# Numbering of the layer-norm statistics slots across the GNN layers and the pre-FFN norm

A Trainium2 kernel in raw Bass, reviewed for correctness before it was run.

## The reference

~~~python
import numpy as np
import jax
import jax.numpy as jnp
def _softmax(x, axis=-1):
    return jax.nn.softmax(x, axis=axis)
def _gelu(x):
    return jax.nn.gelu(x, approximate=True)
def _silu(x):
    return jax.nn.silu(x)
def _sigmoid(x):
    return jax.nn.sigmoid(x)
def _layernorm(x, axis=-1, eps=1e-05):
    m = jnp.mean(x, axis=axis, keepdims=True)
    v = jnp.var(x, axis=axis, keepdims=True)
    return (x - m) / jnp.sqrt(v + eps)
def _scatter_add(tgt, idx, src, axis=0):
    return tgt.at[idx].add(src)
def _segment_sum(src, seg, n):
    return jax.ops.segment_sum(src, seg, n)
kernel_name = 'mk_gps_d1_gnn_r32_5451c4'
def setup_inputs(seed: int=0):
    np.random.seed(seed)
    _w = jnp.asarray
    def _rec_inputs():
        import jax
        import jax.numpy as jnp
        _gk = jax.random.key(seed)
        x = -6.415e-05 + 1 * jax.random.normal(jax.random.fold_in(_gk, 1), (625, 512), jnp.float32)
        _s = jax.random.randint(jax.random.fold_in(_gk, 2), (5000,), 0, 625, jnp.int32)
        _d = jax.random.randint(jax.random.fold_in(_gk, 3), (5000,), 0, 625, jnp.int32)
        _loop = jnp.arange(625, dtype=jnp.int32)
        src = jnp.concatenate([_s, _d, _loop])
        dst = jnp.concatenate([_d, _s, _loop])
        _o = jnp.argsort(dst, stable=True)
        src = src[_o]
        dst = dst[_o]
        return (x, src, dst)
    x, src, dst = _rec_inputs()
    def _L0_gnn_setup():
        import jax, jax.numpy as jnp
        import numpy as np
        N_NODES = 625
        N_EDGES = 10000
        D_IN = 512
        D_HID = 512
        EPS = 1e-05
        def _xavier(key, shape):
            fan_in, fan_out = (shape[1], shape[0])
            limit = np.sqrt(6.0 / (fan_in + fan_out)).astype(np.float32)
            return jax.random.uniform(key, shape, jnp.float32, -limit, limit)
        def _sage_conv(h, src, dst, Wl, bl, Wr):
            msg = h[src]
            s = jax.ops.segment_sum(msg, dst, num_segments=N_NODES)
            cnt = jax.ops.segment_sum(jnp.ones((src.shape[0], 1), h.dtype), dst, num_segments=N_NODES)
            agg = s / jnp.maximum(cnt, 1.0)
            return agg @ Wl.T + bl + h @ Wr.T
        def _layer_norm(h, g, b):
            mu = jnp.mean(h, axis=-1, keepdims=True)
            var = jnp.mean((h - mu) ** 2, axis=-1, keepdims=True)
            return (h - mu) * jax.lax.rsqrt(var + EPS) * g + b
        def _prelu(h, a):
            return jnp.where(h >= 0, h, a * h)
        key = jax.random.key(seed)
        ks = jax.random.split(key, 16)
        x = jax.random.normal(ks[0], (N_NODES, D_IN), jnp.float32)
        edge_index = jax.random.randint(ks[1], (2, N_EDGES), 0, N_NODES, jnp.int64)
        dims = [(D_IN, D_HID), (D_HID, D_HID), (D_HID, D_HID)]
        inp = {'x': x, 'edge_index': edge_index}
        for i, (din, dout) in enumerate(dims):
            inp[f'Wl{i}'] = _xavier(ks[2 + 3 * i], (dout, din))
            inp[f'bl{i}'] = jnp.zeros((dout,), jnp.float32)
            inp[f'Wr{i}'] = _xavier(ks[3 + 3 * i], (dout, din))
            inp[f'g{i}'] = jnp.ones((dout,), jnp.float32)
            inp[f'b{i}'] = jnp.zeros((dout,), jnp.float32)
        inp['a_prelu'] = jnp.full((1,), 0.25, jnp.float32)
        return inp
    _L0_gnn_all = _L0_gnn_setup()
    _L0_gnn_in = {k: v for k, v in _L0_gnn_all.items() if k in ('Wl0', 'bl0', 'Wr0', 'g0', 'b0', 'Wl1', 'bl1', 'Wr1', 'g1', 'b1', 'Wl2', 'bl2', 'Wr2', 'g2', 'b2', 'a_prelu')}
    del _L0_gnn_all
    def _L0_mix_setup():
        import jax, jax.numpy as jnp
        import numpy as np
        DIM = 512
        H = 8
        C = 64
        HID = H * C
        NMEM = H
        def _rmsnorm_seq(x, w):
            n = jnp.sqrt(jnp.sum(x * x, axis=2, keepdims=True))
            return x / jnp.maximum(n, 1e-12) * w * jnp.asarray(DIM ** 0.5, x.dtype)
        key = jax.random.key(seed)
        ks = jax.random.split(key, 7)
        b, n = (4, 128)
        x = jax.random.normal(ks[0], (b, n, DIM), dtype=jnp.float32)
        norm_w = jnp.ones((1, 1, DIM), dtype=jnp.float32)
        w_qkv = jax.random.normal(ks[1], (DIM, 3 * HID), dtype=jnp.float32) / np.sqrt(DIM)
        mem_kv = jax.random.normal(ks[2], (2, H, C, NMEM), dtype=jnp.float32)
        w_out = jax.random.normal(ks[3], (HID, DIM), dtype=jnp.float32) / np.sqrt(HID)
        b_out = jax.random.normal(ks[4], (DIM,), dtype=jnp.float32) * 0.01
        out_norm_w = jnp.ones((1, 1, DIM), dtype=jnp.float32)
        return {'x': x, 'norm_w': norm_w, 'w_qkv': w_qkv, 'mem_kv': mem_kv, 'w_out': w_out, 'b_out': b_out, 'out_norm_w': out_norm_w}
    _L0_mix_all = _L0_mix_setup()
    _L0_mix_in = {k: v for k, v in _L0_mix_all.items() if k in ('norm_w', 'w_qkv', 'mem_kv', 'w_out', 'b_out', 'out_norm_w')}
    del _L0_mix_all
    def _L0_ffn_setup():
        import jax, jax.numpy as jnp
        import numpy as np
        B, T, D = (4, 512, 512)
        N = 128
        key = jax.random.key(seed)
        ks = jax.random.split(key, 6)
        x = jax.random.normal(ks[0], (B, T, D), dtype=jnp.float32)
        positions = jax.random.normal(ks[1], (N, D), dtype=jnp.float32) * 0.1
        scales = jnp.ones((N,), dtype=jnp.float32) * 10.0
        value_weight = jax.random.normal(ks[2], (N, D, D), dtype=jnp.float32) * 0.02
        out_W = jax.random.normal(ks[3], (D, D), dtype=jnp.float32) * (1.0 / np.sqrt(D))
        out_b = jax.random.normal(ks[4], (D,), dtype=jnp.float32) * 0.01
        return {'x': x, 'positions': positions, 'scales': scales, 'value_weight': value_weight, 'out_W': out_W, 'out_b': out_b}
    _L0_ffn_all = _L0_ffn_setup()
    _L0_ffn_in = {k: v for k, v in _L0_ffn_all.items() if k in ('positions', 'scales', 'value_weight', 'out_W', 'out_b')}
    del _L0_ffn_all
    return {'x': x, 'src': src, 'dst': dst, 'L0_gnn_Wl0': _L0_gnn_in['Wl0'], 'L0_gnn_bl0': _L0_gnn_in['bl0'], 'L0_gnn_Wr0': _L0_gnn_in['Wr0'], 'L0_gnn_g0': _L0_gnn_in['g0'], 'L0_gnn_b0': _L0_gnn_in['b0'], 'L0_gnn_Wl1': _L0_gnn_in['Wl1'], 'L0_gnn_bl1': _L0_gnn_in['bl1'], 'L0_gnn_Wr1': _L0_gnn_in['Wr1'], 'L0_gnn_g1': _L0_gnn_in['g1'], 'L0_gnn_b1': _L0_gnn_in['b1'], 'L0_gnn_Wl2': _L0_gnn_in['Wl2'], 'L0_gnn_bl2': _L0_gnn_in['bl2'], 'L0_gnn_Wr2': _L0_gnn_in['Wr2'], 'L0_gnn_g2': _L0_gnn_in['g2'], 'L0_gnn_b2': _L0_gnn_in['b2'], 'L0_gnn_a_prelu': _L0_gnn_in['a_prelu'], 'L0_mix_norm_w': _L0_mix_in['norm_w'], 'L0_mix_w_qkv': _L0_mix_in['w_qkv'], 'L0_mix_mem_kv': _L0_mix_in['mem_kv'], 'L0_mix_w_out': _L0_mix_in['w_out'], 'L0_mix_b_out': _L0_mix_in['b_out'], 'L0_mix_out_norm_w': _L0_mix_in['out_norm_w'], 'L0_ffn_positions': _L0_ffn_in['positions'], 'L0_ffn_scales': _L0_ffn_in['scales'], 'L0_ffn_value_weight': _L0_ffn_in['value_weight'], 'L0_ffn_out_W': _L0_ffn_in['out_W'], 'L0_ffn_out_b': _L0_ffn_in['out_b']}
def reference(x, src, dst, L0_gnn_Wl0, L0_gnn_bl0, L0_gnn_Wr0, L0_gnn_g0, L0_gnn_b0, L0_gnn_Wl1, L0_gnn_bl1, L0_gnn_Wr1, L0_gnn_g1, L0_gnn_b1, L0_gnn_Wl2, L0_gnn_bl2, L0_gnn_Wr2, L0_gnn_g2, L0_gnn_b2, L0_gnn_a_prelu, L0_mix_norm_w, L0_mix_w_qkv, L0_mix_mem_kv, L0_mix_w_out, L0_mix_b_out, L0_mix_out_norm_w, L0_ffn_positions, L0_ffn_scales, L0_ffn_value_weight, L0_ffn_out_W, L0_ffn_out_b):
    import jax
    import jax.numpy as jnp
    def _L0_gnn_ref(x, edge_index, Wl0, bl0, Wr0, g0, b0, Wl1, bl1, Wr1, g1, b1, Wl2, bl2, Wr2, g2, b2, a_prelu):
        import jax, jax.numpy as jnp
        import numpy as np
        N_NODES = 625
        N_EDGES = 10000
        D_IN = 512
        D_HID = 512
        EPS = 1e-05
        def _xavier(key, shape):
            fan_in, fan_out = (shape[1], shape[0])
            limit = np.sqrt(6.0 / (fan_in + fan_out)).astype(np.float32)
            return jax.random.uniform(key, shape, jnp.float32, -limit, limit)
        def _sage_conv(h, src, dst, Wl, bl, Wr):
            msg = h[src]
            s = jax.ops.segment_sum(msg, dst, num_segments=N_NODES)
            cnt = jax.ops.segment_sum(jnp.ones((src.shape[0], 1), h.dtype), dst, num_segments=N_NODES)
            agg = s / jnp.maximum(cnt, 1.0)
            return agg @ Wl.T + bl + h @ Wr.T
        def _layer_norm(h, g, b):
            mu = jnp.mean(h, axis=-1, keepdims=True)
            var = jnp.mean((h - mu) ** 2, axis=-1, keepdims=True)
            return (h - mu) * jax.lax.rsqrt(var + EPS) * g + b
        def _prelu(h, a):
            return jnp.where(h >= 0, h, a * h)
        src, dst = (edge_index[0], edge_index[1])
        params = [(Wl0, bl0, Wr0, g0, b0), (Wl1, bl1, Wr1, g1, b1), (Wl2, bl2, Wr2, g2, b2)]
        h = x
        residual = 0.0
        for Wl, bl, Wr, g, b in params:
            h = residual + _sage_conv(h, src, dst, Wl, bl, Wr)
            h = _layer_norm(h, g, b)
            h = _prelu(h, a_prelu)
            residual = h
        return h
    def _L0_mix_ref(x, norm_w, w_qkv, mem_kv, w_out, b_out, out_norm_w):
        import jax, jax.numpy as jnp
        import numpy as np
        DIM = 512
        H = 8
        C = 64
        HID = H * C
        NMEM = H
        def _rmsnorm_seq(x, w):
            n = jnp.sqrt(jnp.sum(x * x, axis=2, keepdims=True))
            return x / jnp.maximum(n, 1e-12) * w * jnp.asarray(DIM ** 0.5, x.dtype)
        b, n, _ = x.shape
        scale = jnp.asarray(C ** (-0.5), x.dtype)
        xn = _rmsnorm_seq(x, norm_w)
        qkv = xn @ w_qkv
        q, k, v = jnp.split(qkv, 3, axis=2)
        def to_heads(t):
            return t.reshape(b, n, H, C).transpose(0, 2, 3, 1)
        q, k, v = map(to_heads, (q, k, v))
        mk = jnp.broadcast_to(mem_kv[0], (b, H, C, NMEM))
        mv = jnp.broadcast_to(mem_kv[1], (b, H, C, NMEM))
        k = jnp.concatenate([mk, k], axis=-1)
        v = jnp.concatenate([mv, v], axis=-1)
        q = jax.nn.softmax(q, axis=-2) * scale
        k = jax.nn.softmax(k, axis=-1)
        context = jnp.einsum('bhdn,bhen->bhde', k, v)
        out = jnp.einsum('bhde,bhdn->bhen', context, q)
        out = out.transpose(0, 3, 1, 2).reshape(b, n, HID)
        out = out @ w_out + b_out
        return _rmsnorm_seq(out, out_norm_w)
    def _L0_ffn_ref(x, positions, scales, value_weight, out_W, out_b):
        import jax, jax.numpy as jnp
        import numpy as np
        B, T, D = (4, 512, 512)
        N = 128
        diff = x[:, :, None, :] - positions[None, None, :, :]
        distances = jnp.linalg.norm(diff, axis=-1)
        interactions = scales / (distances + 0.1)
        attn = jax.nn.softmax(interactions, axis=-1)
        out = jnp.einsum('btn,btd,nde->bte', attn, x, value_weight)
        return out @ out_W.T + out_b
    edge_index = jnp.stack([src, dst])
    xn = _layernorm(x, axis=-1)
    x = x + _L0_gnn_ref(xn, edge_index, L0_gnn_Wl0, L0_gnn_bl0, L0_gnn_Wr0, L0_gnn_g0, L0_gnn_b0, L0_gnn_Wl1, L0_gnn_bl1, L0_gnn_Wr1, L0_gnn_g1, L0_gnn_b1, L0_gnn_Wl2, L0_gnn_bl2, L0_gnn_Wr2, L0_gnn_g2, L0_gnn_b2, L0_gnn_a_prelu) + _L0_mix_ref(xn[None], L0_mix_norm_w, L0_mix_w_qkv, L0_mix_mem_kv, L0_mix_w_out, L0_mix_b_out, L0_mix_out_norm_w)[0]
    x = x + _L0_ffn_ref(_layernorm(x, axis=-1)[None], L0_ffn_positions, L0_ffn_scales, L0_ffn_value_weight, L0_ffn_out_W, L0_ffn_out_b)[0]
    return x
_drawn_inputs = setup_inputs
def setup_inputs(seed=0):
    import zlib
    import numpy as np
    out = dict(_drawn_inputs(seed))
    spreads = {'L0_gnn_bl0': (0.0, 0.1),
     'L0_gnn_g0': (1.0, 0.2),
     'L0_gnn_b0': (0.0, 0.1),
     'L0_gnn_bl1': (0.0, 0.1),
     'L0_gnn_g1': (1.0, 0.2),
     'L0_gnn_b1': (0.0, 0.1),
     'L0_gnn_bl2': (0.0, 0.1),
     'L0_gnn_g2': (1.0, 0.2),
     'L0_gnn_b2': (0.0, 0.1),
     'L0_mix_norm_w': (1.0, 0.2),
     'L0_mix_out_norm_w': (1.0, 0.2),
     'L0_ffn_scales': (10.0, 0.6)}
    factors = {'L0_ffn_positions': 8.0, 'L0_ffn_out_b': 8.0}
    for name, (base, spread) in spreads.items():
        noise = np.random.default_rng([zlib.crc32(name.encode()), seed]).standard_normal(out[name].shape)
        drawn = base * np.exp(spread * noise) if base else spread * noise
        out[name] = jnp.asarray(drawn.astype(out[name].dtype))
    for name, factor in factors.items():
        out[name] = (out[name] * factor).astype(out[name].dtype)
    return out
~~~

## The kernel before

This version deadlocked:

~~~text
DeadlockException: Deadlock detected!
simulate(): machine quiescent with 19 timeline(s) still parked — deadlock:
  core 0 I-1580: parked on SemWait { wait: SyncWait { sync_type: semaphore, id: 126, ant_name: Some("std_ready"), wait_mode: sem_ge_imm, wait_value: Some(21), wait_reg: None }, receive_overhead_ns: 7 }
  core 0 I-1582: parked on DeviceAcquire { device: Engine { engine: DVE, component: WAIT_STAGE }, role: OTHER, parts: DeviceParts { mask: 65535, mode: 0 } }
  core 0 I-1584: parked on DeviceAcquire { device: Engine { engine: DVE, component: WAIT_STAGE }, role: OTHER, parts: DeviceParts { mask: 65535, mode: 0 } }
  core 0 I-3566: parked on SemWait { wait: SyncWait { sync_type: semaphore, id: 147, ant_name: Some("x2n_ready"), wait_mode: sem_ge_imm, wait_value: Some(1), wait_reg: None }, receive_overhead_ns: 12 }
  core 0 I-4163: parked on SemWait { wait: SyncWait { sync_type: semaphore, id: 96, ant_name: Some("barrier_Pool_Activation_PE_DVE_SP_gather"), wait_mode: sem_ge_imm, wait_value: Some(4), wait_reg: None }, receive_overhead_ns: 8 }
  core 0 I-4166: parked on SemWait { wait: SyncWait { sync_type: semaphore, id: 113, ant_name: Some("stage_split"), wait_mode: sem_ge_reg, wait_value: None, wait_reg: Some("SP_tmp_109") }, receive_overhead_ns: 0 }
  core 0 I-521: parked on SemWait { wait: SyncWait { sync_type: semaphore, id: 125, ant_name: Some("var_ready"), wait_mode: sem_ge_imm, wait_value: Some(21), wait_reg: None }, receive_overhead_ns: 8 }
[cut]
~~~

Parts that the change does not touch are left out, as marked.

~~~python
from contextlib import ExitStack
import concourse.bass as bass
from concourse import mybir
F32 = mybir.dt.float32
F32R = mybir.dt.float32r
BF16 = mybir.dt.bfloat16
I16 = mybir.dt.int16
I32 = mybir.dt.int32
ALU = mybir.AluOpType
ACT = mybir.ActivationFunctionType
AX = mybir.AxisListType
def gps_kernel(nc, x, src, dst, gnn_w, gnn_rows, a_prelu, norm_w, w_qkv, mem_k, mem_v, w_out, b_out,
               out_norm_w, pos_t, scales, value_w, out_wt, out_b, out):
    NODES, D = x.shape
    TP = 125
    T = NODES // TP
    TW = TP + 1
    TT = T * TW
    SA = 3 * TW
    SB = TT - SA
    K = D // 128
    EDGES = src.shape[0]
    EC = EDGES // TP
    OHW = 128
    OHR = 5
    HEADS, C = 8, 64
    J = HEADS // 2
    NMEM = mem_v.shape[0]
    LAYERS = len(gnn_rows)
    EXPERTS = value_w.shape[0]
    U = 4
    LN_EPS = 1e-5
    RMS_EPS = 1e-12
    ROOT_D = float(D) ** 0.5
    Q_SCALE = float(C) ** -0.5
    stage_k, stage_v, stage_q, stage_o = range(4)
    def stage_r(l):
        return 4 + 2 * l
    def stage_l(l):
        return 5 + 2 * l
    PRE = 4 + 2 * LAYERS
    stage_out = PRE + EXPERTS
    kp = "(p k) n -> p k n"
    stage_src = {
        stage_k: w_qkv[:, D:2 * D].rearrange(kp, k=K),
        stage_v: w_qkv[:, 2 * D:3 * D].rearrange(kp, k=K),
        stage_q: w_qkv[:, 0:D].rearrange(kp, k=K),
        stage_o: w_out.rearrange("(j p) n -> p j n", p=128),
        stage_out: out_wt.rearrange(kp, k=K),
    }
    for l in range(LAYERS):
        stage_l_t, stage_r_t = gnn_w[l]
        stage_src[stage_r(l)] = stage_r_t.rearrange(kp, k=K)
        stage_src[stage_l(l)] = stage_l_t.rearrange(kp, k=K)
    def raw_slot(s):
        return s % 2 if s < PRE else (s - PRE) % U
    def raw_loads(s):
        if s < PRE:
            return s // 2 + 1
        return (PRE // 2 if raw_slot(s) < 2 else 0) + (s - PRE) // U + 1
    JOBS = [("xrT", i) for i in range(T)]
    for j in range(J):
        JOBS += [("kTa", j), ("kTb", j)]
    JOBS += [("v", i) for i in range(T)]
    JOBS += [("kN", i) for i in range(T)] + [("kM", 0)]
    JOBS += [("q", 0), ("q", 1), ("ctx", 0)] + [("q", i) for i in range(2, T)]
    JOBS += [("qT", i) for i in range(T)]
    for j in range(J):
        JOBS += [("oTa", j), ("oTb", j)]
    JOBS += [("mo", i) for i in range(T)] + [("p2", 0)]
    JOBS += [("hT", 0, i) for i in range(T)]
    for l in range(LAYERS):
        JOBS += [("sT", l, b) for b in range(K + K // 2)]
        if l > 0:
            JOBS += [("hT", l, T - 1)]
        nxt = [("hT", l + 1, i) if l + 1 < LAYERS else ("x2T", i) for i in range(T)]
        for i in range(T):
            JOBS += [("z", l, i)]
            if i >= 1:
                JOBS += [nxt[i - 1]]
    JOBS += [("d", 0), ("x2T", T - 1), ("d", 1)]
    NJ = len(JOBS)
    JOB = {name: n for n, name in enumerate(JOBS)}
    BANKS = 8
    BW = 512
    def after(*name):
        return JOB[name] + 1
    SPLIT = [n for n in JOBS if n[0] in ("xrT", "v", "kN", "qT", "oTa", "oTb", "hT", "sT", "x2T")]
    def hi_after(*name):
        return SPLIT.index(name) + 1
    def ln_index(group, i):
        return group * T + i
    NLN = (LAYERS + 2) * T
    ctx = ExitStack()
    with ctx:
        def sb(name, shape, dt=F32, stack=ctx):
            return stack.enter_context(nc.sbuf_tensor(name, shape, dt))
        def sem(name):
            return ctx.enter_context(nc.semaphore(name))
        ident = sb("ident", [128, 128])
        ones = sb("ones", [128, 128])
        iota = sb("iota", [128, T * OHW], I16)
        zeros = sb("zeros", [128, BW], BF16)
        src_i = sb("src_i", [TP, EC], I32)
        dst_i = sb("dst_i", [TP, EC], I32)
        src_f = sb("src_f", [TP, EC])
        dst_f = sb("dst_f", [TP, EC])
        work = sb("work", [128, OHR * 2 * T * OHW], BF16)
        onehot = work[:, :].rearrange("p (u s n) -> p u s n", u=OHR, s=2)
        workf = work[:, :].bitcast(F32)
        counts = workf.rearrange("p (t n) -> p t n", t=T)
        def scratch(n):
            return workf[:, n * BW:(n + 1) * BW]
        ctx_f = scratch(2).rearrange("p (j e) -> p j e", j=J)
        act_dump = scratch(3)
        pos_sq = scratch(4).rearrange("p (k n) -> p k n", k=K)
        recip_cnt = sb("recip_cnt", [128, TT])
        attn_t = sb("attn", [TP, T, EXPERTS])
        h = sb("h", [TP, T, D])
        xm_t = sb("xm", [128, T * BW])
        xm = xm_t[0:TP, :].rearrange("p (t n) -> p t n", t=T)
        k_exp = xm_t[:, 0:J * TT].rearrange("p (j n) -> p j n", j=J)
        R = [[sb(f"r{n}_{part}", [128, T * BW], F32R) for part in ("hi", "lo")] for n in range(3)]
        def cols(n):
            return [a[:, 0:K * TT].rearrange("p (k n) -> p k n", k=K) for a in R[n]]
        def rows(n):
            return [a[0:TP, :].rearrange("p (t n) -> p t n", t=T) for a in R[n]]
        xr_c, s_c, x2_c = cols(0), cols(0), cols(0)
        kn_r, q_c, h_r = rows(1), cols(1), rows(1)
        v_r, o_c, h_c = rows(2), cols(2), cols(2)
        acc_c = cols(1)
        pos_hl = [a[:, 0:K * EXPERTS].rearrange("p (k n) -> p k n", k=K) for a in R[2]]
        split_w = [[sb(f"w{n}_{part}", [128, K, D], F32R) for part in ("hi", "lo")] for n in range(2)]
        layer_rows = sb("layer_rows", [TP, 2, 3, D])
        b_out_row = sb("b_out_row", [TP, D])
        out_norm_row = sb("out_norm_row", [TP, D])
        out_b_row = sb("out_b_row", [TP, D])
        scales_row = sb("scales_row", [TP, EXPERTS])
        p2_row = sb("p2_row", [TP, EXPERTS])
        a_col = sb("a_col", [128, 1])
        nw_col = sb("nw_col", [128, K])
        memk = sb("memk", [128, J, NMEM])
        memk_exp = sb("memk_exp", [128, J, NMEM])
        memk_n = sb("memk_n", [NMEM, D])
        memv = sb("memv", [NMEM, D])
        pos = sb("pos", [128, K, EXPERTS])
        ctx_hl = [sb(f"ctx_{part}", [128, J, 128], F32R) for part in ("hi", "lo")]
        bn6 = sb("bn6", [TP, NLN, 6])
        mean_var = sb("mean_var", [TP, NLN, 2])
        ln_std = sb("ln_std", [TP, NLN])
        ln_rstd = sb("ln_rstd", [TP, NLN])
        xr_norm = sb("xr_norm", [TP, 3, T])
        mo_norm = sb("mo_norm", [TP, 3, T])
        k_max = sb("k_max", [128, J, 3])
        k_neg = sb("k_neg", [128, J])
        k_sum = sb("k_sum", [128, J, 3])
        k_rsum = sb("k_rsum", [128, J])
        q_max = sb("q_max", [TP, T, HEADS])
        q_sum = sb("q_sum", [TP, T, HEADS])
        x2_sq = sb("x2_sq", [TP, T])
        a_max = sb("a_max", [TP, T])
        a_sum = sb("a_sum", [TP, T])
        raw = [sb(f"raw{n}", [128, K, D]) for n in range(2)]
        graph = ExitStack()
        adj = [sb(f"adj_{part}", [TP, T, TT], F32R, graph) for part in ("hi", "lo")]
        graph.close()
        raw += [sb(f"raw{n}", [128, K, D]) for n in range(2, U)]
        psum = ctx.enter_context(nc.psum_tensor("psum", [128, BANKS * BW], F32))
        def bank_at(n):
            return psum[:, (n % BANKS) * BW:(n % BANKS + 1) * BW]
        def bank(*name):
            return bank_at(JOB[name])
        def transposed(b):
            return b[:, 0:K * TW].rearrange("p (k n) -> p k n", k=K)
        def expert_bank(t):
            return bank_at(NJ + t)
        count_psum = psum[0:TP, 0:T * T * OHW].rearrange("p (t n) -> p t n", t=T)
        colsum_a = psum[:, 7 * BW:7 * BW + SA]
        colsum_b = psum[:, 6 * BW + 256:6 * BW + 256 + SB]
        TAIL = [("aT", 0)]
        for i in range(1, T):
            TAIL += [("aT", i), ("fo", i - 1)]
        TAIL += [("fo", T - 1)]
        def tail_after(*name):
            return TAIL.index(name) + 1
        def tail_bank(*name):
            return bank_at(NJ + T + TAIL.index(name))
        edges_loaded = sem("edges_loaded")
        x_loaded = sem("x_loaded")
        x_again = sem("x_again")
        rows_loaded = sem("rows_loaded")
        layer_rows_loaded = [sem(f"layer_rows_loaded{n}") for n in range(2)]
        mem_loaded = sem("mem_loaded")
        pos_loaded = sem("pos_loaded")
        raw_loaded = [sem(f"raw_loaded{n}") for n in range(U)]
        stage_hi = sem("stage_hi")
        stage_split = sem("stage_split")
        iota_ready = sem("iota_ready")
        const_ready = sem("const_ready")
        pads_ready = sem("pads_ready")
        onehots_ready = sem("onehots_ready")
        onehots_used = sem("onehots_used")
        counted = sem("counted")
        counts_copied = sem("counts_copied")
        colsum_ready = sem("colsum_ready")
        adj_scaled = sem("adj_scaled")
        adj_hi = sem("adj_hi")
        adj_split = sem("adj_split")
        var_ready = sem("var_ready")
        std_ready = sem("std_ready")
        xn_ready = sem("xn_ready")
        xr_norm_ready = sem("xr_norm_ready")
        xr_ready = sem("xr_ready")
        bank_full = sem("bank_full")
        bank_free = sem("bank_free")
        hi_ready = sem("hi_ready")
        k_max_ready = sem("k_max_ready")
        k_exp_ready = sem("k_exp_ready")
        ctx_hi_ready = sem("ctx_hi_ready")
        ctx_split = sem("ctx_split")
        q_exp_ready = sem("q_exp_ready")
        q_ready = sem("q_ready")
        mo_norm_ready = sem("mo_norm_ready")
        h_ready = sem("h_ready")
        h_hi_ready = sem("h_hi_ready")
        h_split = sem("h_split")
        h_biased = sem("h_biased")
        pos_sq_ready = sem("pos_sq_ready")
        pos_hi_ready = sem("pos_hi_ready")
        pos_split = sem("pos_split")
        x2n_ready = sem("x2n_ready")
        x2_sq_ready = sem("x2_sq_ready")
        dist_sq_ready = sem("dist_sq_ready")
        dist_ready = sem("dist_ready")
        logits_ready = sem("logits_ready")
        exps_ready = sem("exps_ready")
        tile_full = sem("tile_full")
        tile_free = sem("tile_free")
        tail_full = sem("tail_full")
        tail_hi = sem("tail_hi")
        tail_free = sem("tail_free")
        out_ready = sem("out_ready")
        stored = sem("stored")
        dve_step = sem("dve_step")
        act_step = sem("act_step")
        pool_step = sem("pool_step")
        block = ctx.enter_context(nc.Block())
        @block.sync
        def _(sp):
            def load_stage(s):
                if s < PRE:
                    if s >= 2:
                        sp.wait_ge(stage_split, s - 1)
                elif s < PRE + 2:
                    sp.wait_ge(stage_split, s - 1)
                elif s < PRE + U:
                    sp.wait_ge(bank_full, after("sT", LAYERS - 1, K + K // 2 - 1))
                else:
                    sp.wait_ge(stage_split, s - U + 1)
                source = stage_src[s] if s in stage_src else value_w[s - PRE].rearrange(kp, k=K)
                sp.dma_start(raw[raw_slot(s)][:, :, :], source).then_inc(raw_loaded[raw_slot(s)], 16)
            sp.dma_start(src_i[:, :], src.rearrange("(p c) -> p c", p=TP)).then_inc(edges_loaded, 16)
            sp.dma_start(dst_i[:, :], dst.rearrange("(p c) -> p c", p=TP)).then_inc(edges_loaded, 16)
            sp.dma_start(h[:, :, :], x.rearrange("(t p) n -> p t n", p=TP)).then_inc(x_loaded, 16)
            load_stage(0)
            load_stage(1)
            sp.dma_start(nw_col[:, :], norm_w.rearrange("(p k) -> p k", k=K)).then_inc(mem_loaded, 16)
            sp.dma_start(memk[:, :, :], mem_k.rearrange("(j p) m -> p j m", p=128)).then_inc(mem_loaded, 16)
            sp.dma_start(memv[:, :], mem_v).then_inc(mem_loaded, 16)
            def row(dest, source, done):
                sp.dma_start(dest, source.partition_broadcast(TP)).then_inc(done, 16)
            row(b_out_row[:, :], b_out, rows_loaded)
            row(out_norm_row[:, :], out_norm_w, rows_loaded)
            row(out_b_row[:, :], out_b, rows_loaded)
            row(scales_row[:, :], scales, rows_loaded)
            sp.dma_start(a_col[:, :], a_prelu.partition_broadcast(128)).then_inc(rows_loaded, 16)
            for l in range(2):
                for n, source in enumerate(gnn_rows[l]):
                    row(layer_rows[:, l, n, :], source, layer_rows_loaded[l])
            sp.dma_start(pos[:, :, :], pos_t.rearrange(kp, k=K)).then_inc(pos_loaded, 16)
            load_stage(2)
            load_stage(3)
            sp.wait_ge(bank_full, after("qT", T - 1))
            sp.dma_start(xm, x.rearrange("(t p) n -> p t n", p=TP)).then_inc(x_again, 16)
            for s in range(4, 8):
                load_stage(s)
            for l in range(2, LAYERS):
                sp.wait_ge(h_ready, T * (l - 1))
                for n, source in enumerate(gnn_rows[l]):
                    row(layer_rows[:, l % 2, n, :], source, layer_rows_loaded[l % 2])
            for s in range(8, PRE + U):
                load_stage(s)
# ... lines 293 to 304 left out
        def _(pool):
# ... lines 306 to 318 left out
            for n in range(2):
                for a in R[n]:
                    pool.memset(a[:, :].bitcast(F32), 0.0).then_inc(pads_ready, 1)
            for l in range(1, LAYERS):
                pool.wait_ge(layer_rows_loaded[l % 2], 48 * (l // 2 + 1))
                for i in range(T):
# ... lines 325 to 329 left out
        def _(act):
# ... lines 331 to 422 left out
            def s_hi(l):
                for m in range(K):
                    hi_of(("sT", l, m), s_c[0][:, m, 0:SA], bank("sT", l, m)[:, 0:SA])
                for m in range(0, K, 2):
                    b = ("sT", l, K + m // 2)
                    hi_of(b, s_c[0][:, m:m + 2, SA:TT], bank(*b)[:, 0:2 * SB].rearrange("p (m n) -> p m n", m=2))
            for l in range(LAYERS):
                s_hi(l)
                if l > 0:
                    hi_of_tile(("hT", l, T - 1), T - 1, h_c)
                for i in range(T):
                    ln_std_of(ln_index(1 + l, i))
                    if l + 1 < LAYERS:
                        h_hi(l + 1, i)
                        if i >= 1:
                            hi_of_tile(("hT", l + 1, i - 1), i - 1, h_c)
                    else:
                        ln_std_of(ln_index(1 + LAYERS, i))
                        act.wait_ge(x2n_ready, i + 1)
                        act.activation(act_dump[0:TP, :], h[:, i, :], ACT.Square,
                                       accum_out=x2_sq[:, i:i + 1]).then_inc(x2_sq_ready, 1)
                        if i >= 1:
                            hi_of_tile(("x2T", i - 1), i - 1, x2_c)
                if l + 1 < LAYERS:
                    split_stage(stage_r(l + 1))
                    split_stage(stage_l(l + 1))
# ... lines 449 to 475 left out
        def _(dve):
# ... lines 477 to 656 left out
            def s_lo(l):
                for m in range(K):
                    lo_of(("sT", l, m), s_c, bank("sT", l, m)[:, 0:SA], lambda a: a[:, m, 0:SA])
                for m in range(0, K, 2):
                    b = ("sT", l, K + m // 2)
                    lo_of(b, s_c, bank(*b)[:, 0:2 * SB].rearrange("p (m n) -> p m n", m=2),
                          lambda a: a[:, m:m + 2, SA:TT])
            for l in range(LAYERS):
                s_lo(l)
                if l > 0:
# ... lines 667 to 669 left out
                for i in range(T):
# ... lines 671 to 683 left out
                    dve.scalar_tensor_tensor(out=h[:, i, :], in0=tmp, scalar=0.0, in1=h[:, i, :],
                                             op0=ALU.max, op1=ALU.add).then_inc(h_ready, 1)
                    if l + 1 < LAYERS:
                        h_lo(l + 1, i)
                        if i >= 1:
                            lo_of_tile(("hT", l + 1, i - 1), i - 1, h_c)
                    else:
                        dve.wait_ge(h_ready, T * l + i + 1)
                        link(dve.tensor_tensor(xm[:, i, :], xm[:, i, :], h[:, i, :], ALU.add))
                        n = ln_index(1 + LAYERS, i)
                        ln_stats(n, xm[:, i, :])
                        ln_apply(n, h[:, i, :], xm[:, i, :]).then_inc(x2n_ready, 1)
                        if i >= 1:
                            lo_of_tile(("x2T", i - 1), i - 1, x2_c)
                if l + 1 < LAYERS:
                    split_stage(stage_r(l + 1))
                    split_stage(stage_l(l + 1))
# ... lines 701 to 767 left out
        def _(pe):
# ... lines 769 to 888 left out
            pe.wait_ge(adj_split, T)
            for l in range(LAYERS):
                banks = [start_job(("sT", l, b)) for b in range(K + K // 2)]
                for i in range(T):
# ... lines 893 to 905 left out
                for i in range(T):
# ... lines 907 to 912 left out
                    tile_product(dest, s_c, i, weights(stage_l(l)), start=False).then_inc(bank_full, 1)
                    if i >= 1 and l + 1 < LAYERS:
                        pe.wait_ge(h_ready, T * l + i)
                        transposes(("hT", l + 1, i - 1), lambda k: h[:, i - 1, k::K])
# ... lines 917 to 956 left out
def kernel(**inputs):
# ... lines 958 to 962 left out
    def dram(name, array):
        array = np.ascontiguousarray(array)
        arrays[name] = array
        return nc.dram_tensor(name, array.shape, mybir.dt.from_np(array.dtype), kind="ExternalInput").ap()
# ... lines 967 to 974 left out
    out = nc.dram_tensor("out", (nodes, features), F32, kind="ExternalOutput").ap()
# ... lines 976 to 989 left out
~~~

## The change

Every layer norm in the kernel gets a slot number from `ln_index`. The number picks its columns in `bn6`, `mean_var`, `ln_std` and `ln_rstd`, and also the count awaited on `var_ready` and `std_ready`. In the last GNN layer, each node tile is normalised for the layer and then, once added to the residual, normalised again for the FFN, so the two groups alternate tile by tile. The new numbering follows that alternating order, so that slot numbers rise in the order in which the statistics are produced.

~~~diff
--- before.py
+++ after.py
@@ -88,9 +88,11 @@
     SPLIT = [n for n in JOBS if n[0] in ("xrT", "v", "kN", "qT", "oTa", "oTb", "hT", "sT", "x2T")]
     def hi_after(*name):
         return SPLIT.index(name) + 1
     def ln_index(group, i):
-        return group * T + i
+        if group < LAYERS:
+            return group * T + i
+        return LAYERS * T + 2 * i + group - LAYERS
     NLN = (LAYERS + 2) * T
     ctx = ExitStack()
     with ctx:
         def sb(name, shape, dt=F32, stack=ctx):
~~~

## The check

The check is the build for the chip, then a run in the instruction-level simulator with its race detector on. The run must end, and the outputs must be finite and agree with the reference within bounds. The ways it can end:

A. it passes
B. a data race: two accesses to the same memory (SBUF, PSUM or DRAM) that nothing orders, a PSUM bank conflict among them
C. a semaphore race: a wait that different increments can meet, or an increment or clear that is not ordered with a wait and can change what the wait sees
D. deadlock or hang: instructions wait on each other for ever, whether the build finds the cycle, the simulator stops, or the run times out
E. NaN or inf turns up in an output or on the way
F. wrong values: finite, but they differ from the reference by more than the check allows
G. a read of memory that was never written or still holds another tile's data, or an access out of bounds
H. the build refuses the kernel: no space, an operand or instruction that the hardware rules do not allow, or a check of the builder such as low-precision accumulation
I. the chip stops the program with an error

## The review, before the run

**What the old version shows.** ACT was parked on `var_ready` >= 21 and a Vector instruction on `std_ready` >= 21. With T = 5 and LAYERS = 3, the old `ln_index(4, 0)` was 20, so the wait for count 21 came after only 16 increments. PE was parked on `x2n_ready` >= 1, behind the same stall. SP was parked on a register wait of `stage_split`, which fits the expert prefetch.

**New numbers.** Groups 0, 1 and 2 keep slots 0–14. Group 3 (last layer, `1 + l` with l = 2) gets 15, 17, 19, 21, 23. Group 4 (`1 + LAYERS`) gets 16, 18, 20, 22, 24. The map is one-to-one and its largest value is 24, below `NLN` = 25, so no slot is shared or out of bounds.

**Order on both engines.**
- ACT calls `ln_std_of(ln_index(1 + l, i))` and then `ln_std_of(ln_index(1 + LAYERS, i))` for each i, giving 15, 16, 17, and so on.
- DVE's elided lines 671–683 should normalise the layer tile. The visible code then does `ln_stats(n, xm[:, i, :])` and `ln_apply(n, ...)` for group 4, in the same order.
- The k-th increment therefore serves slot k-1, and waits of slot + 1 can be met.

**Cycle check in the last layer.**
- At i = 0, DVE gives var 16 and ACT std 16; DVE finishes h and gives var 17; ACT gives std 17; DVE gives `x2n_ready` 1; ACT squares the tile.
- At i = 1, ACT reaches `hi_of_tile(("x2T", 0), ...)` only after `x2n_ready` 2. DVE raises that before its own `lo_of_tile` for x2T 0.
- PE had already passed z(2,1), so nothing closes a loop. Tiles 2–4 repeat the pattern.

**PSUM banks.** Counting `JOBS` gives NJ = 104. Layer 2 begins at job 85, z(2,0) is 92, x2T 0 is 94, d 0 is 101, x2T 4 is 102 and d 1 is 103. The visible DVE order of z and x2T up to x2T 3 matches `JOBS`. Experts take banks 0–4, the distance jobs end in banks 5–7, and the tail starts at bank 5. The layout is consistent.

**Buffers used again.**
- `x2_c` aliases `s_c` in R[0]. The write of x2T i-1 follows its `bank_full`, and PE issues that job after z(2,i), so the old s columns of tile i-1 are already read. Later z products read other columns. `h_c` had the same pattern in layers 0 and 1.
- `h[:, i, :]` is overwritten by `ln_apply` after DVE has added it into `xm`. ACT and PE read it behind `x2n_ready`.
- `raw2` and `raw3` reuse the memory of `adj`, behind `bank_full` of the last sT.
- `pos_hl` aliases `h_c` in R[2]. x2T 3 comes after z(2,4) on PE, so a split placed after the layer loop is safe. The split itself is not shown.

**Stage loads.** Stages 10 and 11 wait for `stage_split` 9 and 10, which frees stages 8 and 9. Stage 14 waits for 11, which frees stage 10. `raw_loads` adds five earlier uses for slots 0 and 1, which matches stages 0–9.

**Numerics.** The hi/lo float32r splits and the 1e-5 eps give no reason to expect drift. The change alters no arithmetic.

**Least trust.** The code behind the old stall deserves the least trust: the d jobs, distance and softmax, the expert loop with register waits (its trips, split weight buffers and `tile_free`), and the tail. It had never run to its end and most of it is not shown. A missing wait, or a d 0 / x2T 4 order that ACT and DVE do not share, would appear only now. The visible plan for banks, stages and aliases is coherent, and the repair is exact.

A 0.56, B 0.13, C 0.04, D 0.10, E 0.02, F 0.09, G 0.03, H 0.02, I 0.01

Forecast: A

## The result

The version passed the check.

## Why

**The repaired counts.** The earlier run decides what was wrong: it stopped with waits for `std_ready` 21 and `var_ready` 21. With T = 5 and LAYERS = 3, the old `group * T + i` gave slot 20 to group 4, tile 0, and a wait of slot + 1 is 21.

In code order, ACT's trip i = 0 of the last layer calls `ln_std_of(ln_index(1 + l, i))` for slot 15, then `ln_std_of(ln_index(1 + LAYERS, i))` for slot 20. DVE's trip i = 0 takes the layer's statistics (in lines left out), then runs `ln_stats(n, xm[:, i, :])`, then `ln_apply(n, h[:, i, :], xm[:, i, :])`.

At that point the statistics number 15 + 2 = 17 and the standard deviations 15 + 1 = 16. ACT waited for a 21st statistic, which DVE produces only in later trips. DVE waited for a 21st standard deviation, which ACT produces only after its own wait. Neither could move.

**Why the new numbers hold.** `return LAYERS * T + 2 * i + group - LAYERS` gives group 3 the slots 15, 17, 19, 21, 23 and group 4 the slots 16, 18, 20, 22, 24. This is the order in which the printed ACT trips call `ln_std_of`. For i = 0 the waits become 16 and 17, and for i = 1 they become 18 and 19, each met by statistics that DVE takes before it needs the answer.

Groups 0 to 2 keep 0 to 14. No slot repeats, and the last, 24, fits `NLN = (LAYERS + 2) * T` = 25.

**A slip that would break it (not run).** With `group <= LAYERS` in the test, group 3 would keep 15 to 19 while group 4 took 16, 18, and so on. Slots 16 and 18 would have two owners. The wait of 17 for the layer norm of tile 1 could be met by the pre-FFN statistics of tile 0.

**No new cycle.** ACT does its Square of tile i behind `act.wait_ge(x2n_ready, i + 1)`, and DVE raises `x2n_ready` before its `lo_of_tile` of x2T i-1. ACT's `hi_of_tile` for that job is therefore, as far as the printed lines show, not needed to raise the count to i + 1.

**Reuse of R[0].** `xr_c, s_c, x2_c = cols(0), cols(0), cols(0)` shares memory. `JOBS` places x2T i-1 after z(l, i), and `tile_product(dest, s_c, i, ...)` names tile i. By that order, the s columns of tile i-1 have been read before x2 is written over them. PE's lines for x2T are left out, so this rests on the job order and on the pass.

**Banks and staging.** NJ is 104, so experts take banks 0 to 4, d 0 and d 1 take 5 and 7, x2T 4 takes 6, and the tail starts at 5. Stage 10 waits for `stage_split` 9 and stage 14 for 11, each the split that frees its slot. Slots 2 and 3, over `adj`, are loaded behind `bank_full` of the last sT.

**What is not settled.** The pass shows that the distance jobs, softmax, expert loop and tail ended, with no race reported and values within bounds. The lines that order them are mostly left out. The engines of the instructions parked on `std_ready` and `var_ready` are inferred from the semaphore each awaited.

## On a chip

The Trainium skill's PSUM page says that two engines touching one bank and quadrant at once raise an error and can return wrong data, and that written-bits persist from an earlier kernel. The pass reports no bank conflict, but the start flags of most matmuls are left out and no chip run is shown, so behaviour on a chip stays open.

## The review in hindsight

The forecast was right. The deciding step was to list the new slots as two interleaved runs, 15 to 23 and 16 to 24, compare them with the order of the two `ln_std_of` calls in one trip, and then walk trips 0 and 1 for a second cycle. Recounting `JOBS` to NJ = 104 settled which banks the jobs, experts and tail use.

One figure is loose: "the wait for count 21 came after only 16 increments" holds for `std_ready`. For `var_ready`, DVE's own `ln_stats` of the pre-FFN norm raises the count before DVE's wait for `std_ready`, so the count is 17 when both sides stand still. The conclusion does not change.

Its doubt about the code behind the old stall was fair: the earlier run had not reached that code's end, and most of it is left out above.

## What to carry to other kernels

Where one number is both a storage slot and the count awaited on a semaphore, it must follow the order in which the increments are made, not the grouping that looks tidy. When two groups alternate inside a loop, write out slots, increments and waits for the first two trips on each engine. Then check that the map is one-to-one and stays within the allocated length, since a shared slot could let a wait be met by the wrong increment.
